# A change to a kernel

A Trainium2 kernel in raw Bass. Each change is traced through the code before it is run; then its result is given, and at the end why.

## The inputs

From the reference program:

~~~python
kernel_name = 'mk_adj_preln_d4_adj_r2_1e66c8'
~~~

The reference program's inputs, by name, type and shape:

~~~text
x: float32 [128, 64, 256]
adj: bool [128, 64, 64]
L0_gnn_Wq: float32 [256, 256]
L0_gnn_bq: float32 [256]
L0_gnn_Wk: float32 [256, 256]
L0_gnn_bk: float32 [256]
L0_gnn_Wv: float32 [256, 256]
L0_gnn_bv: float32 [256]
L0_gnn_Wo: float32 [256, 256]
L0_gnn_bo: float32 [256]
L1_gnn_Wq: float32 [256, 256]
L1_gnn_Wk: float32 [256, 256]
L1_gnn_Wv: float32 [256, 256]
L1_gnn_Wo: float32 [256, 256]
L1_gnn_bo: float32 [256]
L2_gnn_W: float32 [4, 256, 256]
L2_gnn_bW: float32 [4, 256]
L2_gnn_attn: float32 [4, 256, 256]
L2_gnn_A_w: float32 [256, 1024]
L2_gnn_fc_w: float32 [256, 256]
L2_gnn_g1_w: float32 [256, 256]
L2_gnn_g2_w: float32 [256, 256]
L2_gnn_gbias: float32 [256]
L3_gnn_map_w: float32 [256, 256]
L3_gnn_map_b: float32 [256]
L3_gnn_q_w: float32 [256, 256]
L3_gnn_q_b: float32 [256]
L3_gnn_k_w: float32 [256, 256]
L3_gnn_k_b: float32 [256]
L3_gnn_gcn_map_w: float32 [256, 256]
L3_gnn_gcn_map_b: float32 [256]
L3_gnn_gcn_W: float32 [32, 32]
~~~

## The kernel

This version passes the check below. Parts that the changes do not touch are left out, as marked.

~~~python
from contextlib import ExitStack
import numpy as np
import concourse.bass as bass
from concourse import mybir
ALU = mybir.AluOpType
ACT = mybir.ActivationFunctionType
AX = mybir.AxisListType
F32 = mybir.dt.float32
F32R = mybir.dt.float32r
BF16 = mybir.dt.bfloat16
U8 = mybir.dt.uint8
P = 128
S = 64
D = 256
KC = D // P
PAIRS = 2
TOK = PAIRS * P
NB = TOK // S
# ... lines 19 to 24 left out
        self.sem, self.per_group, self.base = sem, per_group, 0
# ... lines 26 to 29 left out
        self.reg, self.c, self.slot = reg, c, c % 2
    def back(self, k):
        return Group(self.reg, self.c - k)
    def times(self, n):
        return self.c * n if self.reg is None else self.reg * (2 * n) + self.c * n
    def exists(self, groups):
        return self.reg is not None or 0 <= self.c < groups
def after(eng, signal, g, k=None, apart=None):
    k = signal.per_group if k is None else k
    c = g.c
    if g.reg is None and c >= GROUPS:
        c, k = GROUPS - 1, signal.per_group
    const = signal.base + signal.per_group * c + k
    if g.reg is not None:
        eng.wait_ge(signal.sem, g.reg * (2 * signal.per_group) + const)
        if apart is not None:
            eng.sem_inc(apart.waits_passed.sem, 1)
    elif c >= 0:
        eng.wait_ge(signal.sem, const)
def after_dma(eng, signals, g, apart=None):
    signal = signals[g.slot]
    const = signal.base + 8 * (g.c - g.slot) + 16
    if g.reg is None:
        if g.c >= 0:
            eng.wait_ge(signal.sem, const)
    else:
        eng.wait_ge(signal.sem, g.reg * 16 + const)
        if apart is not None:
            eng.sem_inc(apart.waits_passed.sem, 1)
def run_steps(eng, step, groups, lag):
    head = (lag + 3) // 2 * 2
    body = (groups - head) // 2 * 2
    for s in range(head):
        step(Group(None, s))
    with eng.Fori(head // 2, (head + body) // 2) as i:
        step(Group(i, 0))
        step(Group(i, 1))
    for s in range(head + body, groups + lag):
        step(Group(None, s))
class Core:
    def __init__(self, nc, ctx, groups):
        self.nc, self.ctx, self.groups = nc, ctx, groups
# ... lines 72 to 74 left out
        self.ps = ctx.enter_context(nc.psum_tensor("banks", [P, 8, BANK], F32))
    def named_signal(self, name, per_group=1):
        if name not in self.signals:
            self.signals[name] = Signal(self.ctx.enter_context(self.nc.semaphore(name)), per_group)
# ... lines 79 to 100 left out
        self.sem = sem
# ... lines 102 to 109 left out
    def __init__(self, core, ctx, tag, x_dram, want_f32=False):
        nc = core.nc
        sb = lambda n, shape, dt=F32: ctx.enter_context(nc.sbuf_tensor(f"{tag}_{n}", shape, dt))
        self.core, self.nc, self.x_dram, self.want_f32 = core, nc, x_dram, want_f32
# ... lines 114 to 130 left out
        self.h_ready = s("ln_h_ready")
        self.hT_in_psum = s("hT_in_psum")
        self.hT_hi_ready = s("hT_hi_ready")
        self.hT_lo_ready = s("hT_lo_ready")
# ... lines 135 to 137 left out
        after(sp, self.h_ready, g.back(2), apart=self.core)
# ... lines 139 to 150 left out
        after(dve, self.stats_ready, g, apart=self.core)
# ... lines 152 to 179 left out
    def transpose(self, pe, g, bank):
        after(pe, self.h_ready, g)
        for c in range(KC):
            for p in range(PAIRS):
                last = self.nc.tensor.transpose(self.core.ps[:, bank, c * TOK + p * P:c * TOK + (p + 1) * P],
                                                self.h[:, g.slot, p, c * P:(c + 1) * P], self.core.ident)
        last.then_inc(self.hT_in_psum.sem, 1)
# ... lines 187 to 202 left out
def attention_layer(core, tag, x_dram, y_dram, adj, weights, biases, heads, static_mask):
    nc, ps, groups = core.nc, core.ps, core.groups
    HD = D // heads
    HPC = P // HD
    HH = heads // 2
    TP = BANK // (heads * S)
    NT = PAIRS // TP
    VW = HD + 1
    SCALE = float(HD) ** -0.5
# ... lines 212 to 214 left out
    with ctx:
        sb = lambda n, shape, dt=F32: ctx.enter_context(nc.sbuf_tensor(f"{tag}_{n}", shape, dt))
        ln = LayerNorm(core, ctx, tag, x_dram)
# ... lines 218 to 224 left out
        mask = sb("mask", [P, 2, PAIRS, S], BF16)
        q = sb("q", [P, 2, KC, TOK])
        k_bd = sb("k_bd", [P, 2, KC, NB, HPC, S])
        v_bd = sb("v_bd", [P, 2, PAIRS, 2, HH, 2, VW])
        shifted = sb("shifted", [P, 2, NT, TP * heads, S])
        prob = sb("prob", [P, 2, NT, TP * heads, S])
        smax = sb("smax", [P, 2, NT, TP * heads])
        probT = sb("probT", [P, 2, NT, TP * HH, P])
        rz = sb("rz", [P, 2, PAIRS, heads])
# ... lines 234 to 236 left out
        x_res = sb("x_res", [P, 2, PAIRS, D])
# ... lines 238 to 240 left out
        x_res_loaded, adj_loaded, y_stored = d("x_res_loaded"), d("adj_loaded"), d("y_stored")
        allowed_ready = s("allowed_ready")
        mask_ready = s("mask_ready")
        q_in_psum, k_in_psum, v_in_psum = s("q_in_psum"), s("k_in_psum"), s("v_in_psum")
        q_ready = s("q_ready")
        k_bd_act_ready, k_bd_dve_ready = s("k_bd_act_ready"), s("k_bd_dve_ready")
        v_act_ready, v_dve_ready = s("v_act_ready"), s("v_dve_ready")
        sfx = f"_of_{NT}"
        scores_in_psum = s("scores_in_psum" + sfx, NT)
        smax_ready = s("smax_ready" + sfx, NT)
        shifted_ready = s("shifted_ready" + sfx, NT)
        prob_ready = s("prob_ready" + sfx, NT)
        probT_in_psum = s("probT_in_psum" + sfx, NT)
        probT_ready = s("probT_ready" + sfx, NT)
        o_in_psum, rz_ready, o_ready = s("o_in_psum"), s("rz_ready"), s("o_ready")
        oT_in_psum, oT_hi_ready, oT_lo_ready = s("oT_in_psum"), s("oT_hi_ready"), s("oT_lo_ready")
        proj_in_psum, x_bo_ready, y_ready = s("proj_in_psum"), s("x_bo_ready"), s("y_ready")
# ... lines 258 to 267 left out
        B_HT = B_OT = 0
        B_Q, B_K, B_V, B_PROJ = 1, 2, 3, 3
        B_S, B_O = 4, 6
# ... lines 271 to 279 left out
        def _(sp):
# ... lines 281 to 286 left out
            def step(g):
# ... lines 288 to 304 left out
        def _(pool):
# ... lines 306 to 312 left out
            def step(g):
# ... lines 314 to 336 left out
        def _(act):
# ... lines 338 to 342 left out
            def step(g):
# ... lines 344 to 356 left out
                if c2.exists(groups):
                    for t in range(NT):
                        after(act, shifted_ready, c2, t + 1)
                        after(act, probT_in_psum, c2.back(2), t + 1)
                        nc.scalar.activation(prob[:, c2.slot, t], shifted[:, c2.slot, t], ACT.Exp,
                                             scale=SCALE).then_inc(prob_ready.sem, 1)
# ... lines 363 to 376 left out
                if b1.exists(groups):
                    after(act, k_in_psum, b1)
                    for hp in range(HPC // 2):
                        r0 = hp * HD
                        for c in range(KC):
                            src = ps[r0:r0 + HD, B_K, c * TOK:(c + 1) * TOK].rearrange("p (b t) -> p b t", b=NB)
                            dst = k_bd[r0:r0 + HD, b1.slot, c, :, hp, :]
                            if bk is not None:
                                last = nc.scalar.activation(dst, src, ACT.Identity, bias=b_col[r0:r0 + HD, 1, c:c + 1],
                                                            scale=1.0)
# ... lines 387 to 407 left out
        def _(dve):
# ... lines 409 to 415 left out
            def step(g):
                c2, b1, e = g.back(2), g.back(1), g.back(3)
                def softmax_shift(t):
                    bank = ps[:, B_S + t, :].rearrange("p (h t) -> p h t", t=S)
# ... lines 420 to 454 left out
                if b1.exists(groups):
                    after(dve, k_in_psum, b1)
                    after(dve, scores_in_psum, b1.back(2))
                    for hp in range(HPC // 2, HPC):
                        r0 = hp * HD
# ... lines 460 to 473 left out
                if c2.exists(groups):
                    bank = ps[:, B_O:B_O + PAIRS, 0:heads * VW].rearrange("q p (h e) -> q p h e", h=heads)
# ... lines 476 to 489 left out
        def _(pe):
# ... lines 491 to 493 left out
            ident_bf = core.ident_bf
            def weight(n):
                return (w_hi[:, n], w_lo[:, n])
            def project_T(n, src_hi, src_lo, bank):
                for oc in range(KC):
                    for c in range(KC):
                        last = mm3(nc, ps[:, bank, oc * TOK:(oc + 1) * TOK], weight(n), (src_hi, src_lo),
                                   c == 0, c == KC - 1,
                                   lambda w: w[:, c, oc * P:(oc + 1) * P], lambda a: a[:, c, :])
                return last
            def project(n, src_hi, src_lo, bank):
                for p in range(PAIRS):
                    for c in range(KC):
                        last = mm3(nc, ps[:, bank, p * D:(p + 1) * D], (src_hi, src_lo), weight(n),
                                   c == 0, c == KC - 1,
                                   lambda a: a[:, c, p * P:(p + 1) * P], lambda w: w[:, c, :])
                return last
            def step(g):
                c2, b1, e = g.back(2), g.back(1), g.back(3)
                if c2.exists(groups):
                    u = c2.slot
                    for t in range(NT):
# ... lines 516 to 546 left out
                        last.then_inc(scores_in_psum.sem, 1)
# ... lines 548 to 555 left out
                if b1.exists(groups):
# ... lines 557 to 559 left out
                    project_T(0, ln.hT_hi[:, b1.slot], ln.hT_lo[:, b1.slot], B_Q).then_inc(q_in_psum.sem, 1)
                if e.exists(groups):
# ... lines 562 to 565 left out
                    project(3, oT_hi[:, e.slot], oT_lo[:, e.slot], B_PROJ).then_inc(proj_in_psum.sem, 1)
                if b1.exists(groups):
                    after(pe, k_bd_act_ready, b1.back(1))
                    after(pe, k_bd_dve_ready, b1.back(1))
                    project_T(1, ln.hT_hi[:, b1.slot], ln.hT_lo[:, b1.slot], B_K).then_inc(k_in_psum.sem, 1)
# ... lines 571 to 581 left out
                if b1.exists(groups):
                    after(pe, y_ready, b1.back(2))
                    project(2, ln.hT_hi[:, b1.slot], ln.hT_lo[:, b1.slot], B_V).then_inc(v_in_psum.sem, 1)
                if c2.exists(groups):
# ... lines 586 to 597 left out
                    last.then_inc(o_in_psum.sem, 1)
# ... lines 599 to 619 left out
def load_constants(core, ctx, const):
# ... lines 621 to 624 left out
    core.ident_bf = ctx.enter_context(nc.sbuf_tensor("ident_bf", [P, P], BF16))
    core.static_mask = ctx.enter_context(nc.sbuf_tensor("static_mask", [P, ns], BF16))
    core.minus_half = ctx.enter_context(nc.sbuf_tensor("minus_half", [P, 16], F32))
    core.ident = c[:, 0:P]
    core.eye64 = c[:, P:P + S]
    core.not_eye64 = c[:, P + S:2 * P]
    core.same_batch = c[:, 2 * P:3 * P]
    loaded = core.once("constants_loaded")
    core.waits_passed = core.once("waits_passed")
    core.constants_ready = core.once("constants_ready")
# ... lines 635 to 644 left out
def gated_graph_layer(core, x_dram, y_dram, adj, w, b):
    nc, ps, groups = core.nc, core.ps, core.groups
    heads, HD = 8, D // 8
    HPC, HH = P // HD, heads // 2
    VW = HD + 1
    NT = PAIRS
    SCALE = float(HD) ** -0.5
    THRESHOLD = 0.1
    ctx = ExitStack()
    with ctx:
        sb = lambda n, shape, dt=F32: ctx.enter_context(nc.sbuf_tensor(f"l3_{n}", shape, dt))
        ln = LayerNorm(core, ctx, "l3", x_dram)
# ... lines 657 to 661 left out
        qk_bias = sb("qk_bias", [P, 2, KC])
# ... lines 663 to 665 left out
        mask = sb("mask", [P, 2, PAIRS, S], BF16)
        keep = sb("keep", [P, 2, PAIRS])
        q = sb("q", [P, 2, KC, TOK])
        k_bd = sb("k_bd", [P, 2, KC, NB, HPC, S])
        n_bd = sb("n_bd", [P, 2, KC, NB, HPC, S])
        nT = sb("nT", [P, 2, KC, TOK])
        v_bd = sb("v_bd", [P, 2, PAIRS, 2, HH, 2, VW])
        m = sb("m", [P, 2, PAIRS * heads, HD])
        m_sq = sb("m_sq", [P, 2, PAIRS * heads, HD])
# ... lines 675 to 678 left out
        shifted = sb("shifted", [P, 2, NT, heads, S])
        prob = sb("prob", [P, 2, NT, heads, S])
        linked = sb("linked", [P, 2, NT, heads, S])
        smax = sb("smax", [P, 2, NT, heads])
        z = sb("z", [P, 2, NT, heads])
        rz = sb("rz", [P, 2, NT, heads])
        kz = sb("kz", [P, 2, NT, heads])
        kzs = sb("kzs", [P, 2, NT, heads])
        den = sb("den", [P, 2, NT, heads])
        r_den = sb("r_den", [P, 2, NT, heads])
        factor = sb("factor", [P, 2, NT, heads])
        linkedT = sb("linkedT", [P, 2, NT, HH, P])
        t = sb("t", [P, 2, PAIRS, D])
        x_res = sb("x_res", [P, 2, PAIRS, D])
        y = sb("y", [P, 2, PAIRS, D])
        s, d = core.named_signal, core.named_dma_signal
        x_res_loaded, adj_loaded, y_stored = d("x_res_loaded"), d("adj_loaded"), d("y_stored")
        mask_ready, keep_ready = s("mask_ready"), s("keep_ready")
        q_in_psum, k_in_psum, sem_in_psum, m_in_psum = s("q_in_psum"), s("k_in_psum"), s("v_in_psum"), s("m_in_psum")
# ... lines 698 to 705 stand in the diff
        shifted_ready = s("shifted_ready_of_2", 2)
        prob_ready = s("prob_ready_of_2", 2)
        z_ready = s("z_ready", 2)
        cos_in_psum = s("cos_in_psum", 2)
# ... lines 710 to 723 stand in the diff
        hi_split = core.once("setup_hi_l3")
        preset = core.once("setup_preset_l3")
        made = core.once("setup_made_l3")
        PRESET, MADE = 5, 6
        W_MAP, W_QT, W_KT, W_MAPT, W_GMAP = range(5)
        block = ctx.enter_context(nc.Block())
        @block.sync
        def _(sp):
# ... lines 732 to 737 left out
            for i in range(HPC):
                sp.dma_start(block_w[i * HD:(i + 1) * HD, i * HD:(i + 1) * HD], w["gcn_WT"]).then_inc(w_loaded.sem, 16)
            def step(g):
                if g.exists(groups):
                    ln.load(sp, g)
                    after(sp, mask_ready, g.back(2), apart=core)
# ... lines 744 to 758 stand in the diff
        def _(pool):
            nc.gpsimd.memset(block_w[:], 0.0).then_inc(zeroed.sem, 1)
            nc.gpsimd.memset(k_bd[:], 0.0).then_inc(preset.sem, 1)
            nc.gpsimd.memset(n_bd[:], 0.0).then_inc(preset.sem, 1)
            nc.gpsimd.memset(v_bd[:], 0.0).then_inc(preset.sem, 1)
            pool.wait_ge(preset.sem, 3)
            nc.gpsimd.memset(v_bd[0:S, :, :, :, :, 0, HD:VW], 1.0).then_inc(preset.sem, 1)
            nc.gpsimd.memset(v_bd[S:P, :, :, :, :, 1, HD:VW], 1.0).then_inc(preset.sem, 1)
            core.wait_constants(pool)
            def step(g):
# ... lines 769 to 771 left out
                if b1.exists(groups):
                    u = b1.slot
                    after(pool, norm_cl_ready, b1)
                    after(pool, n_ready, b1.back(2))
                    nc.gpsimd.tensor_tensor(r_norm[:, u], norm_cl[:, u], core.minus_half[:, 0:PAIRS * heads],
                                            ALU.pow).then_inc(r_norm_ready.sem, 1)
                    after(pool, r_norm_ready, b1)
                    after(pool, nT_in_psum, b1.back(2))
                    nc.gpsimd.tensor_tensor(n[:, u], m[:, u], r_norm[:, u].unsqueeze(2).to_broadcast([P, PAIRS * heads, HD]),
                                            ALU.mult).then_inc(n_ready.sem, 1)
            run_steps(pool, step, groups, 1)
        @block.scalar
        def _(act):
            act.wait_ge(folded.sem, 1)
            for i, bank in ((0, 0), (1, 1), (3, 2)):
                nc.scalar.activation(w_hi[:, i], ps[:, bank, :].rearrange("p (c n) -> p c n", c=KC),
                                     ACT.Copy).then_inc(hi_split.sem, 1)
            nc.scalar.activation(w_hi[:, 2], w_stage[:, W_MAPT], ACT.Copy).then_inc(hi_split.sem, 1)
            core.wait_constants(act)
            act.wait_ge(preset.sem, PRESET)
# ... lines 792 to 812 stand in the diff
                    after(act, scores_in_psum, b1.back(2))
                    for c in range(KC):
# ... lines 815 to 846 stand in the diff
            dve.wait_ge(folded.sem, 1)
            for j, (i, bank) in enumerate(((0, 0), (1, 1), (3, 2))):
                dve.wait_ge(hi_split.sem, j + 1)
                nc.vector.tensor_tensor(w_lo[:, i], ps[:, bank, :].rearrange("p (c n) -> p c n", c=KC), w_hi[:, i],
# ... lines 851 to 853 left out
            nc.vector.tensor_tensor(qk_bias[:], ps[:, 3, 0:2 * KC].rearrange("p (a c) -> p a c", a=2), b_col[:, 1:3],
                                    ALU.add).then_inc(made.sem, 1)
            nc.vector.tensor_copy(sem_bias[:], ps[:, 4, 0:D]).then_inc(made.sem, 1)
            core.wait_constants(dve)
# ... lines 858 to 864 stand in the diff
                    after(dve, scores_in_psum, c2, i + 1)
                    nc.vector.reduce_max(smax[:, u, i], bank, AX.X).then_inc(smax_ready.sem, 1)
                    after(dve, smax_ready, c2, i + 1)
                    after(dve, prob_ready, c2.back(2), i + 1)
                    nc.vector.tensor_tensor(shifted[:, u, i], bank,
                                            smax[:, u, i].unsqueeze(2).to_broadcast([P, heads, S]),
                                            ALU.subtract).then_inc(shifted_ready.sem, 1)
# ... lines 872 to 897 stand in the diff
                    ln.statistics(dve, g, first=False)
                    after_dma(dve, adj_loaded, g)
                    after(dve, scores_in_psum, g.back(2))
# ... lines 901 to 933 stand in the diff
                        for par in range(2):
                            def of_parity(ap):
                                return ap.rearrange("q p (j a e) -> q p j a e", j=HH, a=2)[:, :, :, par, :]
                            r0 = bb * S
                            last = nc.vector.tensor_tensor(
                                v_bd[par * S:(par + 1) * S, u, :, bb, :, par, 0:HD],
                                of_parity(ps[r0:r0 + S, B_SEM, :].rearrange("q (p n) -> q p n", p=PAIRS)),
                                of_parity(sem_bias[r0:r0 + S].unsqueeze(1).to_broadcast([S, PAIRS, D])), ALU.add)
# ... lines 942 to 980 stand in the diff
            for i, wt in ((0, W_QT), (1, W_KT)):
                for jc in range(KC):
                    for c in range(KC):
                        nc.tensor.matmul(ps[:, i, jc * D:(jc + 1) * D], w_stage[:, W_MAP, c, jc * P:(jc + 1) * P],
# ... lines 985 to 993 left out
            for c in range(KC):
                last = nc.tensor.matmul(ps[:, 4, c * P:(c + 1) * P], b_col[:, 3, c:c + 1].to_broadcast([P, P]), block_w[:],
# ... lines 996 to 1002 left out
            def project_T(i, g, bank):
                for oc in range(KC):
                    for c in range(KC):
                        last = mm3(nc, ps[:, bank, oc * TOK:(oc + 1) * TOK], weight(i), (ln.hT_hi[:, g.slot], ln.hT_lo[:, g.slot]),
                                   c == 0, c == KC - 1, lambda a: a[:, c, oc * P:(oc + 1) * P], lambda a: a[:, c, :])
                return last
            def project(i, g, bank):
                for p in range(PAIRS):
                    for c in range(KC):
                        last = mm3(nc, ps[:, bank, p * D:(p + 1) * D], (ln.hT_hi[:, g.slot], ln.hT_lo[:, g.slot]), weight(i),
                                   c == 0, c == KC - 1, lambda a: a[:, c, p * P:(p + 1) * P], lambda a: a[:, c, :])
                return last
            def by_head(i, bank, stationary, moving, start, u):
                for bb in range(2):
                    pb = 2 * i + bb
                    for c in range(KC):
                        last = nc.tensor.matmul(ps[bb * S:(bb + 1) * S, bank, c * HPC * S:(c + 1) * HPC * S],
                                                stationary[:, u, c, pb * S:(pb + 1) * S], moving[:, u, c, pb],
                                                start=start and c == 0, stop=True, skip_group_check=True)
# ... lines 1022 to 1028 stand in the diff
                    after(pe, linked_ready, c2, 1)
                by_head(i, B_COS, nT, n_bd, True, c2.slot).then_inc(cos_in_psum.sem, 1)
            def transpose_linked(c2, i):
                after(pe, linked_ready, c2, i + 1)
                li = linked[:, c2.slot, i].rearrange("p h t -> p (h t)")
# ... lines 1034 to 1092 stand in the diff
                                last = nc.tensor.matmul(ps[bb * S:(bb + 1) * S, B_O + p, j * 2 * VW:(j + 1) * 2 * VW],
# ... lines 1094 to 1100 stand in the diff
    H = 4
    CH = H * KC
    WC = H * D + H
    THIRDS = ((0, 344), (344, 344), (688, WC - 688))
    ctx = ExitStack()
    with ctx:
# ... lines 1107 to 1116 left out
        ln = LayerNorm(core, ctx, "l2", x_dram, want_f32=True)
        adj_u8 = sb("adj_u8", [P, 2, PAIRS, S], U8)
        adj = sb("adj", [P, 2, PAIRS, S])
        gT = sb("gT", [P, H, KC, TOK])
# ... lines 1121 to 1124 left out
        cat_hi, cat_lo = sb("cat_hi", [P, CH, TOK], F32R), sb("cat_lo", [P, CH, TOK], F32R)
# ... lines 1126 to 1132 left out
        x_res = sb("x_res", [P, 2, PAIRS, D])
        y = sb("y", [P, 2, PAIRS, D])
        s, d = core.named_signal, core.named_dma_signal
        x_res_loaded, adj_loaded, y_stored = d("x_res_loaded"), d("adj_loaded"), d("y_stored")
# ... lines 1137 to 1141 left out
        scores_in_psum = s("scores_in_psum_of_1", 1)
# ... lines 1143 to 1147 left out
        yT_in_psum, y_ready = s("proj_in_psum"), s("y_ready")
# ... lines 1149 to 1153 left out
        B_HT = B_YT = 0
        B_G, B_WH, B_HF = (1, 2, 3, 1), (2, 3, 1, 2, 3, 1), 2
        B_S = B_GATE = 4
# ... lines 1157 to 1161 left out
        def _(sp):
            def step(g):
# ... lines 1164 to 1171 left out
                if r.exists(groups):
                    after(sp, y_ready, r.back(2), apart=core)
                    sp.dma_start(x_res[:, r.slot], tokens_of(x_dram, r)).then_inc(x_res_loaded[r.slot].sem, 16)
                e = g.back(3)
                if e.exists(groups):
                    after(sp, y_ready, e, apart=core)
                    sp.dma_start(tokens_of(y_dram, e), y[:, e.slot]).then_inc(y_stored[e.slot].sem, 16)
# ... lines 1179 to 1182 left out
        def _(pool):
            nc.gpsimd.memset(a_bd[:], 0.0).then_inc(zeroed.sem, 1)
            pool.wait_ge(zeroed.sem, 1)
            def step(g):
# ... lines 1187 to 1189 left out
                if c2.exists(groups):
                    after(pool, th_ready, c2)
                    after(pool, hp_in_psum, c2.back(1))
                    nc.gpsimd.tensor_tensor(a_bd[0:S, :, :, 0, :], th[0:S],
                                            adj[0:S, c2.slot].unsqueeze(2).to_broadcast([S, PAIRS, H, S]),
                                            ALU.mult).then_inc(a_pool_ready.sem, 1)
                if b1.exists(groups):
                    after_dma(pool, adj_loaded, b1)
                    after(pool, a_dve_ready, b1.back(2), apart=core)
                    nc.gpsimd.tensor_scalar(adj[:, b1.slot], adj_u8[:, b1.slot], 1.0, None,
                                            ALU.mult).then_inc(adj_ready.sem, 1)
# ... lines 1201 to 1209 left out
        def _(act):
            def step(g):
# ... lines 1212 to 1220 left out
                if c2.exists(groups):
# ... lines 1222 to 1228 left out
                    nc.scalar.activation(ha_hi[:], halves(B_HA), ACT.Copy).then_inc(ha_hi_ready.sem, 1)
                if b1.exists(groups):
# ... lines 1231 to 1234 left out
                    nc.scalar.activation(hf[:, b1.slot], halves(B_HF), ACT.Copy).then_inc(hf_hi_ready.sem, 1)
# ... lines 1236 to 1247 left out
        def _(dve):
            dve.wait_ge(zeroed.sem, 1)
            def step(g):
                c2, b1, e = g.back(2), g.back(1), g.back(3)
                def evacuate_g(h):
# ... lines 1253 to 1255 left out
                    nc.vector.tensor_tensor(gT[:, h], halves(B_G[h]), v_col[:, h].unsqueeze(2).to_broadcast([P, KC, TOK]),
                                            ALU.add).then_inc(g_ready.sem, 1)
                def evacuate_wh(i):
# ... lines 1259 to 1263 left out
                    nc.vector.tensor_tensor(wh[:, p, c0:c0 + n], ps[:, B_WH[i], 0:n], wh_bias[:, c0:c0 + n],
                                            ALU.add).then_inc(wh_ready.sem, 1)
# ... lines 1266 to 1272 left out
                if e.exists(groups):
# ... lines 1274 to 1276 left out
                    nc.vector.scalar_tensor_tensor(out=part[:], in0=gate[:], scalar=1.0, in1=diff[:], op0=ALU.add,
                                                   op1=ALU.mult).then_inc(blend_steps.sem, 1)
# ... lines 1279 to 1327 left out
        def _(pe):
            pe.wait_ge(zeroed.sem, 1)
            def step(g):
# ... lines 1331 to 1364 left out
                if c2.exists(groups):
# ... lines 1366 to 1369 left out
                    for p in range(PAIRS):
                        cols = slice(p * H * S, (p + 1) * H * S)
                        nc.tensor.matmul(ps[:, B_S, cols], core.same_batch[:],
                                         c_diag[:, p].rearrange("q h t -> q (h t)"), start=True, stop=False,
                                         skip_group_check=True)
                        for b in range(2):
                            t0 = p * P + b * S
                            for c in range(KC):
                                last = nc.tensor.matmul(ps[b * S:(b + 1) * S, B_S, cols], ln.hT[:, u, c, t0:t0 + S],
                                                        gT[:, :, c, t0:t0 + S], start=False, stop=True,
                                                        skip_group_check=True)
# ... lines 1381 to 1432 left out
def graph_attention_weights(core, w, g_w_hi, g_w_lo, wh_w_hi, wh_w_lo, aw_hi, aw_lo, sq_hi, sq_lo, v_col, wh_bias,
                            half_gbias):
    nc, ps = core.nc, core.ps
    H = 4
    CH = H * KC
    HD = H * D
# ... lines 1439 to 1546 left out
        core = Core(nc, ctx, GROUPS)
# ... lines 1548 to 1595 left out
~~~

## The check

Each version is built for the chip and then run in the instruction-level simulator with its race detector on. The run must end, and the outputs must be finite and agree with the reference within bounds. A version can fail by a data race, a semaphore race, a deadlock, NaN or inf, wrong values, a read of memory that it has not written, or a refusal by the build. The simulator fills memory that was never written with NaN and refuses most reads of bytes that still belong to an earlier tile.

## Change 1, to the kernel above

~~~diff
--- before.py
+++ after.py
@@ -698,8 +698,8 @@
         q_ready, m_ready, m_sq_ready = s("q_ready"), s("m_ready"), s("m_sq_ready")
         norm_sq_ready, norm_cl_ready, r_norm_ready = s("norm_sq_ready"), s("norm_cl_ready"), s("r_norm_ready")
         n_ready, nT_in_psum, nT_ready = s("n_ready"), s("nT_in_psum"), s("nT_ready")
-        n_bd_dve_ready = s("n_bd_dve_ready")
-        k_bd_act_ready, k_bd_dve_ready = s("k_bd_act_ready"), s("k_bd_dve_ready")
+        n_bd_ready = s("n_bd_ready")
+        k_bd_ready = s("k_bd_act_ready")
         sem_ready = s("v_dve_ready")
         scores_in_psum = s("scores_in_psum_of_2", 2)
         smax_ready = s("smax_ready_of_2", 2)
@@ -710,14 +710,15 @@
         linked_ready = s("linked_ready", 2)
         linkedT_in_psum = s("probT_in_psum_of_2", 2)
         linkedT_ready = s("probT_ready_of_2", 2)
-        o_in_psum, factor_steps, t_ready, y_ready = s("o_in_psum"), s("factor_steps", 6), s("o_ready"), s("y_ready")
+        kz_steps, factor_steps = s("kz_steps", 2), s("factor_steps", 4)
+        o_in_psum, t_ready, y_ready = s("o_in_psum"), s("o_ready"), s("y_ready")
         used = ln.used + ["x_res_loaded", "adj_loaded", "y_stored", "mask_ready", "keep_ready", "q_in_psum", "k_in_psum",
                           "v_in_psum", "m_in_psum", "q_ready", "m_ready", "m_sq_ready", "norm_sq_ready", "norm_cl_ready",
-                          "r_norm_ready", "n_ready", "nT_in_psum", "nT_ready", "n_bd_dve_ready", "k_bd_act_ready",
-                          "k_bd_dve_ready", "v_dve_ready", "scores_in_psum_of_2", "smax_ready_of_2", "shifted_ready_of_2",
+                          "r_norm_ready", "n_ready", "nT_in_psum", "nT_ready", "n_bd_ready", "k_bd_act_ready",
+                          "v_dve_ready", "scores_in_psum_of_2", "smax_ready_of_2", "shifted_ready_of_2",
                           "prob_ready_of_2", "z_ready", "cos_in_psum", "linked_ready", "probT_in_psum_of_2",
-                          "probT_ready_of_2", "o_in_psum", "factor_steps", "o_ready", "y_ready"]
-        B_HT, B_Q, B_K, B_M, B_SEM, B_S, B_COS, B_O = 0, 1, 2, 1, 2, 3, 5, 6
+                          "probT_ready_of_2", "o_in_psum", "kz_steps", "factor_steps", "o_ready", "y_ready"]
+        B_HT, B_Q, B_M, B_K, B_SEM, B_S, B_COS, B_O = 0, 1, 2, 1, 2, 3, 5, 6
         w_loaded = core.once("setup_loaded_l3")
         zeroed = core.once("setup_zeroed_l3")
         folded = core.once("setup_folded_l3")
@@ -744,15 +745,15 @@
                     after(sp, keep_ready, g.back(2), apart=core)
                     sp.dma_start(adj_u8[:, g.slot], adj[bass.ds(g.times(TOK), TOK), :]
                                  .rearrange("(p q) t -> q p t", q=P)).then_inc(adj_loaded[g.slot].sem, 16)
-                r = g.back(1)
+                r = g.back(2)
                 if r.exists(groups):
                     after(sp, y_ready, r.back(2), apart=core)
                     sp.dma_start(x_res[:, r.slot], tokens_of(x_dram, r)).then_inc(x_res_loaded[r.slot].sem, 16)
-                e = g.back(2)
+                e = g.back(3)
                 if e.exists(groups):
                     after(sp, y_ready, e, apart=core)
                     sp.dma_start(tokens_of(y_dram, e), y[:, e.slot]).then_inc(y_stored[e.slot].sem, 16)
-            run_steps(sp, step, groups, 2)
+            run_steps(sp, step, groups, 3)
             for e in (groups - 2, groups - 1):
                 after_dma(sp, y_stored, Group(None, e))
         @block.gpsimd
@@ -792,21 +793,19 @@
             act.wait_ge(made.sem, MADE)
             def step(g):
                 c2, b1 = g.back(2), g.back(1)
-                if c2.exists(groups):
-                    u = c2.slot
-                    after(act, nT_in_psum, c2)
-                    after(act, cos_in_psum, c2.back(2))
-                    for hp in range(HPC // 2):
-                        r0 = hp * HD
-                        nc.scalar.activation(n_bd[r0:r0 + HD, u, :, :, hp, :],
-                                             ps[r0:r0 + HD, B_HT, :].rearrange("p (c b t) -> p c b t", c=KC, b=NB), ACT.Copy)
-                    nc.scalar.activation(nT[0:S, u], ps[0:S, B_HT, :].rearrange("p (c t) -> p c t", c=KC),
-                                         ACT.Copy).then_inc(nT_ready.sem, 1)
-                    for i in range(NT):
-                        after(act, shifted_ready, c2, i + 1)
-                        after(act, linked_ready, c2.back(2), i + 1)
-                        after(act, z_ready, c2.back(2), i + 1)
-                        nc.scalar.activation(prob[:, u, i], shifted[:, u, i], ACT.Exp, scale=SCALE).then_inc(prob_ready.sem, 1)
+                def exponentials(i):
+                    after(act, shifted_ready, c2, i + 1)
+                    after(act, linked_ready, c2.back(2), i + 1)
+                    after(act, z_ready, c2.back(2), i + 1)
+                    nc.scalar.activation(prob[:, c2.slot, i], shifted[:, c2.slot, i], ACT.Exp,
+                                         scale=SCALE).then_inc(prob_ready.sem, 1)
+                def evacuate_linkedT(i):
+                    after(act, linkedT_in_psum, c2, i + 1)
+                    after(act, o_in_psum, c2.back(2))
+                    nc.scalar.activation(linkedT[:, c2.slot, i], ps[:, B_S + i, :].rearrange("p (j k) -> p j k", k=P),
+                                         ACT.Copy).then_inc(linkedT_ready.sem, 1)
+                if c2.exists(groups):
+                    exponentials(0)
                 if b1.exists(groups):
                     u = b1.slot
                     after(act, q_in_psum, b1)
@@ -815,32 +814,39 @@
                         last = nc.scalar.activation(q[:, u, c], ps[:, B_Q, c * TOK:(c + 1) * TOK], ACT.Identity,
                                                     bias=qk_bias[:, 0, c:c + 1], scale=1.0)
                     last.then_inc(q_ready.sem, 1)
+                if c2.exists(groups):
+                    exponentials(1)
+                    after(act, nT_in_psum, c2)
+                    after(act, cos_in_psum, c2.back(2))
+                    for hp in range(HPC):
+                        r0 = hp * HD
+                        last = nc.scalar.activation(
+                            n_bd[r0:r0 + HD, c2.slot, :, :, hp, :],
+                            ps[r0:r0 + HD, B_HT, :].rearrange("p (c b t) -> p c b t", c=KC, b=NB), ACT.Copy)
+                    last.then_inc(n_bd_ready.sem, 1)
+                if b1.exists(groups):
+                    after(act, m_ready, b1)
+                    after(act, norm_sq_ready, b1.back(2))
+                    nc.scalar.activation(m_sq[:, b1.slot], m[:, b1.slot], ACT.Square).then_inc(m_sq_ready.sem, 1)
                 if g.exists(groups):
                     ln.apply(act, g)
                 if b1.exists(groups):
-                    u = b1.slot
                     after(act, k_in_psum, b1)
-                    for hp in range(HPC // 2):
+                    for hp in range(HPC):
                         r0 = hp * HD
                         for c in range(KC):
                             last = nc.scalar.activation(
-                                k_bd[r0:r0 + HD, u, c, :, hp, :],
+                                k_bd[r0:r0 + HD, b1.slot, c, :, hp, :],
                                 ps[r0:r0 + HD, B_K, c * TOK:(c + 1) * TOK].rearrange("p (b t) -> p b t", b=NB),
                                 ACT.Identity, bias=qk_bias[r0:r0 + HD, 1, c:c + 1], scale=1.0)
-                    last.then_inc(k_bd_act_ready.sem, 1)
-                    after(act, m_ready, b1)
-                    after(act, norm_sq_ready, b1.back(2))
-                    nc.scalar.activation(m_sq[:, u], m[:, u], ACT.Square).then_inc(m_sq_ready.sem, 1)
-                if c2.exists(groups):
-                    u = c2.slot
-                    for i in range(NT):
-                        after(act, linkedT_in_psum, c2, i + 1)
-                        after(act, o_in_psum, c2.back(2))
-                        nc.scalar.activation(linkedT[:, u, i], ps[:, B_S + i, :].rearrange("p (j k) -> p j k", k=P),
-                                             ACT.Copy).then_inc(linkedT_ready.sem, 1)
+                    last.then_inc(k_bd_ready.sem, 1)
+                if c2.exists(groups):
+                    evacuate_linkedT(0)
                 if g.exists(groups):
                     after(act, sem_in_psum, g.back(2))
                     ln.evacuate_hi(act, g, B_HT)
+                if c2.exists(groups):
+                    evacuate_linkedT(1)
             run_steps(act, step, groups, 2)
         @block.vector
         def _(dve):
@@ -858,7 +864,7 @@
             dve.wait_ge(preset.sem, PRESET)
             dve.wait_ge(made.sem, MADE)
             def step(g):
-                c2, b1 = g.back(2), g.back(1)
+                c2, b1, e = g.back(2), g.back(1), g.back(3)
                 def softmax_shift(i):
                     u = c2.slot
                     bank = ps[:, B_S + i, :].rearrange("p (h t) -> p h t", t=S)
@@ -872,26 +878,33 @@
                 def link(i):
                     u = c2.slot
                     after(dve, prob_ready, c2, i + 1)
-                    after(dve, factor_steps, c2.back(2))
-                    nc.vector.reduce_sum(z[:, u, i], prob[:, u, i], AX.X).then_inc(z_ready.sem, 1)
                     after(dve, cos_in_psum, c2, i + 1)
                     after(dve, linkedT_in_psum, c2.back(2), i + 1)
                     nc.vector.scalar_tensor_tensor(
                         out=linked[:, u, i], in0=ps[:, B_COS, :].rearrange("p (h t) -> p h t", t=S), scalar=THRESHOLD,
                         in1=prob[:, u, i], op0=ALU.is_gt, op1=ALU.mult).then_inc(linked_ready.sem, 1)
                 if c2.exists(groups):
-                    u = c2.slot
-                    after(dve, nT_in_psum, c2)
-                    after(dve, cos_in_psum, c2.back(2))
-                    for hp in range(HPC // 2, HPC):
-                        r0 = hp * HD
-                        nc.vector.tensor_copy(n_bd[r0:r0 + HD, u, :, :, hp, :],
-                                              ps[r0:r0 + HD, B_HT, :].rearrange("p (c b t) -> p c b t", c=KC, b=NB))
-                    nc.vector.tensor_copy(nT[S:P, u], ps[S:P, B_HT, :].rearrange("p (c t) -> p c t", c=KC)).then_inc(
-                        n_bd_dve_ready.sem, 1)
                     softmax_shift(0)
                 if g.exists(groups):
                     ln.statistics(dve, g, first=True)
+                if e.exists(groups):
+                    u = e.slot
+                    bank = ps[:, B_O:B_O + PAIRS, 0:heads * VW].rearrange("q p (h e) -> q p h e", h=heads)
+                    after(dve, kz_steps, e)
+                    after(dve, o_in_psum, e)
+                    nc.vector.tensor_tensor(kzs[:, u], bank[:, :, :, HD], kz[:, u], ALU.mult).then_inc(factor_steps.sem, 1)
+                    after(dve, factor_steps, e, 1)
+                    nc.vector.tensor_scalar(den[:, u], kzs[:, u], 1.0, None, ALU.add).then_inc(factor_steps.sem, 1)
+                    after(dve, factor_steps, e, 2)
+                    nc.vector.reciprocal(r_den[:, u], den[:, u]).then_inc(factor_steps.sem, 1)
+                    after(dve, factor_steps, e, 3)
+                    nc.vector.tensor_tensor(factor[:, u], kz[:, u], r_den[:, u], ALU.mult).then_inc(factor_steps.sem, 1)
+                    after(dve, factor_steps, e)
+                    for p in range(PAIRS):
+                        last = nc.vector.tensor_tensor(
+                            t[:, u, p].rearrange("q (h e) -> q h e", h=heads), bank[:, p, :, 0:HD],
+                            factor[:, u, p].unsqueeze(2).to_broadcast([P, heads, HD]), ALU.mult)
+                    last.then_inc(t_ready.sem, 1)
                 if c2.exists(groups):
                     softmax_shift(1)
                 if g.exists(groups):
@@ -901,33 +914,46 @@
                     nc.vector.tensor_scalar(mask[:, g.slot], adj_u8[:, g.slot], -MASKED, None,
                                             ALU.mult).then_inc(mask_ready.sem, 1)
                 if c2.exists(groups):
-                    link(0)
-                if b1.exists(groups):
-                    after(dve, k_in_psum, b1)
-                    after(dve, scores_in_psum, b1.back(2))
-                    for hp in range(HPC // 2, HPC):
-                        r0 = hp * HD
-                        last = nc.vector.tensor_tensor(
-                            k_bd[r0:r0 + HD, b1.slot, :, :, hp, :],
-                            ps[r0:r0 + HD, B_K, :].rearrange("p (c b t) -> p c b t", c=KC, b=NB),
-                            qk_bias[r0:r0 + HD, 1].unsqueeze(2).unsqueeze(3).to_broadcast([HD, KC, NB, S]), ALU.add)
-                    last.then_inc(k_bd_dve_ready.sem, 1)
+                    after(dve, nT_in_psum, c2)
+                    after(dve, cos_in_psum, c2.back(2))
+                    nc.vector.tensor_copy(nT[:, c2.slot], ps[:, B_HT, :].rearrange("p (c t) -> p c t", c=KC)).then_inc(
+                        nT_ready.sem, 1)
+                if b1.exists(groups):
                     after(dve, m_in_psum, b1)
                     after(dve, n_ready, b1.back(2))
                     nc.vector.tensor_tensor(m[:, b1.slot].rearrange("q (p h) e -> q p (h e)", p=PAIRS),
                                             ps[:, B_M, :].rearrange("q (p n) -> q p n", p=PAIRS),
                                             m_bias[:].unsqueeze(1).to_broadcast([P, PAIRS, D]), ALU.add).then_inc(m_ready.sem, 1)
-                if c2.exists(groups):
-                    link(1)
+                if e.exists(groups):
+                    after(dve, t_ready, e)
+                    after_dma(dve, x_res_loaded, e)
+                    after_dma(dve, y_stored, e.back(2))
+                    nc.vector.scalar_tensor_tensor(out=y[:, e.slot], in0=t[:, e.slot], scalar=0.0, in1=x_res[:, e.slot],
+                                                   op0=ALU.max, op1=ALU.add).then_inc(y_ready.sem, 1)
                 if g.exists(groups):
                     ln.shifts(dve, g)
+                if c2.exists(groups):
+                    for i in range(NT):
+                        after(dve, prob_ready, c2, i + 1)
+                        after(dve, kz_steps, c2.back(2))
+                        nc.vector.reduce_sum(z[:, c2.slot, i], prob[:, c2.slot, i], AX.X).then_inc(z_ready.sem, 1)
                 if b1.exists(groups):
                     u = b1.slot
                     after(dve, m_sq_ready, b1)
                     nc.vector.reduce_sum(norm_sq[:, u], m_sq[:, u], AX.X).then_inc(norm_sq_ready.sem, 1)
+                if c2.exists(groups):
+                    link(0)
+                if b1.exists(groups):
+                    u = b1.slot
                     after(dve, norm_sq_ready, b1)
                     after(dve, r_norm_ready, b1.back(2))
                     nc.vector.tensor_scalar(norm_cl[:, u], norm_sq[:, u], 1e-16, None, ALU.max).then_inc(norm_cl_ready.sem, 1)
+                if c2.exists(groups):
+                    u = c2.slot
+                    after(dve, z_ready, c2)
+                    nc.vector.reciprocal(rz[:, u], z[:, u]).then_inc(kz_steps.sem, 1)
+                if b1.exists(groups):
+                    u = b1.slot
                     after(dve, sem_in_psum, b1)
                     after(dve, o_in_psum, b1.back(2))
                     for bb in range(2):
@@ -942,39 +968,19 @@
                     last.then_inc(sem_ready.sem, 1)
                 if c2.exists(groups):
                     u = c2.slot
-                    bank = ps[:, B_O:B_O + PAIRS, 0:heads * VW].rearrange("q p (h e) -> q p h e", h=heads)
-                    steps = [0]
-                    def factor_step(ins):
-                        steps[0] += 1
-                        ins.then_inc(factor_steps.sem, 1)
-                        after(dve, factor_steps, c2, steps[0])
-                    after(dve, z_ready, c2)
-                    factor_step(nc.vector.reciprocal(rz[:, u], z[:, u]))
+                    link(1)
+                    after(dve, kz_steps, c2, 1)
                     after(dve, keep_ready, c2)
-                    factor_step(nc.vector.tensor_tensor(kz[:, u], rz[:, u], keep[:, u].unsqueeze(2).to_broadcast(
-                        [P, NT, heads]), ALU.mult))
-                    after(dve, o_in_psum, c2)
-                    factor_step(nc.vector.tensor_tensor(kzs[:, u], bank[:, :, :, HD], kz[:, u], ALU.mult))
-                    factor_step(nc.vector.tensor_scalar(den[:, u], kzs[:, u], 1.0, None, ALU.add))
-                    factor_step(nc.vector.reciprocal(r_den[:, u], den[:, u]))
-                    factor_step(nc.vector.tensor_tensor(factor[:, u], kz[:, u], r_den[:, u], ALU.mult))
-                    for p in range(PAIRS):
-                        last = nc.vector.tensor_tensor(
-                            t[:, u, p].rearrange("q (h e) -> q h e", h=heads), bank[:, p, :, 0:HD],
-                            factor[:, u, p].unsqueeze(2).to_broadcast([P, heads, HD]), ALU.mult)
-                    last.then_inc(t_ready.sem, 1)
-                    after(dve, t_ready, c2)
-                    after_dma(dve, x_res_loaded, c2)
-                    after_dma(dve, y_stored, c2.back(2))
-                    nc.vector.scalar_tensor_tensor(out=y[:, u], in0=t[:, u], scalar=0.0, in1=x_res[:, u],
-                                                   op0=ALU.max, op1=ALU.add).then_inc(y_ready.sem, 1)
-                if g.exists(groups):
-                    after(dve, factor_steps, g.back(2))
+                    after(dve, factor_steps, c2.back(2))
+                    nc.vector.tensor_tensor(kz[:, u], rz[:, u], keep[:, u].unsqueeze(2).to_broadcast([P, NT, heads]),
+                                            ALU.mult).then_inc(kz_steps.sem, 1)
+                if g.exists(groups):
+                    after(dve, kz_steps, g.back(2))
                     nc.vector.tensor_scalar(keep[:, g.slot], adj_u8[:, g.slot, :, 0], -1.0, 1.0, ALU.mult,
                                             ALU.add).then_inc(keep_ready.sem, 1)
                     after(dve, sem_in_psum, g.back(2))
                     ln.evacuate_lo(dve, g, B_HT)
-            run_steps(dve, step, groups, 2)
+            run_steps(dve, step, groups, 3)
         @block.tensor
         def _(pe):
             pe.wait_ge(w_loaded.sem, 16 * (10 + HPC))
@@ -1022,7 +1028,7 @@
                 return last
             def cosines(c2, i):
                 after(pe, nT_ready, c2)
-                after(pe, n_bd_dve_ready, c2)
+                after(pe, n_bd_ready, c2)
                 if i == 0:
                     after(pe, linked_ready, c2.back(1))
                 else:
@@ -1034,59 +1040,24 @@
                 for j in range(HH):
                     last = nc.tensor.transpose(ps[:, B_S + i, j * P:(j + 1) * P], li[:, j * P:(j + 1) * P], core.ident)
                 last.then_inc(linkedT_in_psum.sem, 1)
+            def scores(c2, i):
+                after(pe, mask_ready, c2)
+                after(pe, q_ready, c2)
+                after(pe, k_bd_ready, c2)
+                after(pe, linkedT_ready, c2.back(1), i + 1)
+                nc.tensor.matmul(ps[:, B_S + i, :], core.ident_bf[:],
+                                 mask[:, c2.slot, i].unsqueeze(1).to_broadcast([P, heads, S]),
+                                 start=True, stop=False, skip_group_check=True)
+                by_head(i, B_S + i, q, k_bd, False, c2.slot).then_inc(scores_in_psum.sem, 1)
             def step(g):
-                c2, b1 = g.back(2), g.back(1)
-                if c2.exists(groups):
-                    u = c2.slot
-                    after(pe, n_ready, c2)
-                    after(pe, ln.hT_lo_ready, c2.back(-1))
-                    nn = n[:, u].rearrange("q (p h) e -> q p (h e)", p=PAIRS)
-                    for c in range(KC):
-                        for p in range(PAIRS):
-                            last = nc.tensor.transpose(ps[:, B_HT, c * TOK + p * P:c * TOK + (p + 1) * P],
-                                                       nn[:, p, c * P:(c + 1) * P], core.ident)
-                    last.then_inc(nT_in_psum.sem, 1)
-                    for i in range(NT):
-                        after(pe, mask_ready, c2)
-                        after(pe, q_ready, c2)
-                        after(pe, k_bd_act_ready, c2)
-                        after(pe, k_bd_dve_ready, c2)
-                        after(pe, linkedT_ready, c2.back(1), i + 1)
-                        nc.tensor.matmul(ps[:, B_S + i, :], core.ident_bf[:],
-                                         mask[:, u, i].unsqueeze(1).to_broadcast([P, heads, S]),
-                                         start=True, stop=False, skip_group_check=True)
-                        by_head(i, B_S + i, q, k_bd, False, u).then_inc(scores_in_psum.sem, 1)
-                if b1.exists(groups):
-                    after(pe, ln.hT_hi_ready, b1)
-                    after(pe, ln.hT_lo_ready, b1)
-                    after(pe, m_ready, b1.back(1))
-                    project_T(0, b1, B_Q).then_inc(q_in_psum.sem, 1)
-                if c2.exists(groups):
-                    cosines(c2, 0)
-                if b1.exists(groups):
-                    after(pe, sem_ready, b1.back(1))
-                    project_T(1, b1, B_K).then_inc(k_in_psum.sem, 1)
-                    after(pe, q_ready, b1)
-                    project(2, b1, B_M).then_inc(m_in_psum.sem, 1)
-                if c2.exists(groups):
-                    cosines(c2, 1)
-                    transpose_linked(c2, 0)
-                if b1.exists(groups):
-                    after(pe, k_bd_act_ready, b1)
-                    after(pe, k_bd_dve_ready, b1)
-                    project(3, b1, B_SEM).then_inc(sem_in_psum.sem, 1)
-                if c2.exists(groups):
-                    transpose_linked(c2, 1)
-                if g.exists(groups):
-                    after(pe, ln.h_ready, g)
-                    after(pe, nT_ready, g.back(2))
-                    after(pe, n_bd_dve_ready, g.back(2))
-                    ln.transpose(pe, g, B_HT)
-                if c2.exists(groups):
-                    u = c2.slot
-                    after(pe, linkedT_ready, c2)
-                    after(pe, sem_ready, c2)
-                    after(pe, t_ready, c2.back(1))
+                c2, b1, e = g.back(2), g.back(1), g.back(3)
+                if c2.exists(groups):
+                    scores(c2, 0)
+                if e.exists(groups):
+                    u = e.slot
+                    after(pe, linkedT_ready, e)
+                    after(pe, sem_ready, e)
+                    after(pe, t_ready, e.back(1))
                     for p in range(PAIRS):
                         for bb in range(2):
                             for j in range(HH):
@@ -1094,7 +1065,43 @@
                                                         linkedT[:, u, p, j, bb * S:(bb + 1) * S], v_bd[:, u, p, bb, j],
                                                         start=True, stop=True, skip_group_check=True)
                     last.then_inc(o_in_psum.sem, 1)
-            run_steps(pe, step, groups, 2)
+                if c2.exists(groups):
+                    scores(c2, 1)
+                if b1.exists(groups):
+                    after(pe, ln.hT_hi_ready, b1)
+                    after(pe, ln.hT_lo_ready, b1)
+                    after(pe, k_bd_ready, b1.back(1))
+                    project_T(0, b1, B_Q).then_inc(q_in_psum.sem, 1)
+                if c2.exists(groups):
+                    after(pe, n_ready, c2)
+                    after(pe, ln.hT_lo_ready, c2.back(-1))
+                    nn = n[:, c2.slot].rearrange("q (p h) e -> q p (h e)", p=PAIRS)
+                    for c in range(KC):
+                        for p in range(PAIRS):
+                            last = nc.tensor.transpose(ps[:, B_HT, c * TOK + p * P:c * TOK + (p + 1) * P],
+                                                       nn[:, p, c * P:(c + 1) * P], core.ident)
+                    last.then_inc(nT_in_psum.sem, 1)
+                if b1.exists(groups):
+                    after(pe, sem_ready, b1.back(1))
+                    project(2, b1, B_M).then_inc(m_in_psum.sem, 1)
+                    after(pe, q_ready, b1)
+                    project_T(1, b1, B_K).then_inc(k_in_psum.sem, 1)
+                if c2.exists(groups):
+                    cosines(c2, 0)
+                if b1.exists(groups):
+                    after(pe, m_ready, b1)
+                    project(3, b1, B_SEM).then_inc(sem_in_psum.sem, 1)
+                if c2.exists(groups):
+                    cosines(c2, 1)
+                    transpose_linked(c2, 0)
+                if g.exists(groups):
+                    after(pe, ln.h_ready, g)
+                    after(pe, nT_ready, g.back(2))
+                    after(pe, n_bd_ready, g.back(2))
+                    ln.transpose(pe, g, B_HT)
+                if c2.exists(groups):
+                    transpose_linked(c2, 1)
+            run_steps(pe, step, groups, 3)
     core.end_layer(used)
 def graph_attention_layer(core, x_dram, y_dram, w):
     nc, ps, groups = core.nc, core.ps, core.groups
~~~

### Trace

1. The diff, hunk by hunk.
- 698: `n_bd_dve_ready` becomes `n_bd_ready`; `k_bd_ready` is the semaphore `k_bd_act_ready`; `k_bd_dve_ready` leaves this layer.
- 710: new `kz_steps` (2 per group), `factor_steps` 6 to 4; `B_K` 2 to 1, `B_M` 1 to 2. Bank 1 holds Q then K, bank 2 holds M then SEM.
- 744: SP loads `x_res` at `g.back(2)`, stores `y` at `g.back(3)`, lag 3.
- 793, 814: ACT reordered; it writes all of `n_bd` and `k_bd` (`range(HPC)`, HPC = 4), and no longer `nT`.
- 864 to 983: DVE gets stage `e = g.back(3)` (factor chain, `t`, `y`); copies all 128 partitions of `nT` from `B_HT`; the `z` sums leave `link`; lag 3.
- 1028 to 1104: PE reordered, O matmuls move to stage `e`, lag 3.

2. `run_steps`. Lag 3 gives `head = (3 + 3) // 2 * 2 = 6`; lag 2 gives 4. In the DVE loop the deepest reference is `e.back(2)`, group 6 − 5 = 1 on the first trip, so no constant goes negative. The tail runs to `groups + 2`, where `e = groups − 1`. ACT keeps lag 2 and its deepest stage is `c2`, so it still covers every group. GROUPS is left out.

3. Semaphore counts per group. `kz_steps`: the `rz` reciprocal and the `kz` product, 2, as declared. `factor_steps`: `kzs`, `den`, `r_den`, `factor`, 4, as declared. `n_bd_ready`, `k_bd_ready`, `nT_ready`: one each. Do shared names clash with other layers? `k_bd_dve_ready` is gone from `used` and is no longer incremented here; `n_bd_ready` and `kz_steps` are in `used`. The counts agree.

4. Bank 0 (`B_HT`), readers of the transposed `n`. PE step g writes it and increments `nT_in_psum`. ACT then runs `after(act, nT_in_psum, c2)`, `after(act, cos_in_psum, c2.back(2))` and four activations reading `ps[r0:r0 + HD, B_HT, :]` for r0 = 0, 32, 64, 96: all four quadrants. DVE runs the same two waits and `tensor_copy(nT[:, c2.slot], ps[:, B_HT, :]...)`: partitions 0 to 127. Before the change ACT read `hp` 0, 1 and `ps[0:S]` (partitions 0 to 63), DVE read `hp` 2, 3 and `ps[S:P]` (64 to 127), so the quadrants were disjoint. Now both engines read the same bank and the same quadrants.

5. Is there an order between those reads? First trip, step 2, `c2` = group 0, slot 0. ACT before the `n_bd` copies: `exponentials(0)` waits `shifted_ready` ≥ base + 1, the q evacuation, `exponentials(1)` waits `shifted_ready` ≥ base + 2. Both shifts come before the `nT` copy in DVE's step, so ACT learns nothing about that copy. DVE before the `nT` copy: `scores_in_psum`, `smax_ready`, `prob_ready` of `c2.back(2)`, `ln.statistics`, `adj_loaded`, `nT_in_psum`. None of the printed waits is `n_bd_ready`. The body of `ln.statistics` is left out; it concerns group g, whose `ln.apply` on ACT stands after the `n_bd` copies and cannot be its precondition. No ACT wait names `nT_ready`; only PE waits on it, in `cosines` and before `ln.transpose`. Both engines are released by the same increment of `nT_in_psum`. The Trainium skill, "PSUM — Partial Sum Buffer", states that two engines on one bank × quadrant at once collide, a ScalarE read with a VectorE read included, and that readers get wrong data. So these two reads are unordered on every group from group 0.

6. Bank 0, other phases. The `n` transpose at step g waits `ln.hT_lo_ready` of `c2.back(-1)` = g − 1, and `hT_hi_ready` of b1 was awaited just before it, ahead of `project_T(0, ...)`. `ln.transpose` waits `nT_ready` and `n_bd_ready` of g − 2, covering both readers of step 4. The bodies of `evacuate_hi` and `evacuate_lo` are left out. PE's writes are guarded on both sides.

7. Bank 1. Q of b1 waits `k_bd_ready` of `b1.back(1)`; K waits `q_ready` of b1. ACT alone reads it, after `q_in_psum` and `k_in_psum`. Is `k_bd` overwritten under the scores of b1 − 2? ACT's `after(act, scores_in_psum, b1.back(2))` before the q evacuation comes earlier in the same step and closes that.

8. Bank 2. M waits `sem_ready` of `b1.back(1)`, SEM waits `m_ready` of b1; DVE alone reads. `v_bd` of b1 waits `o_in_psum` of b1 − 2 = g − 3, issued early in PE step g. Ordered.

9. Banks 3, 4, 5. `scores(c2, i)` waits `linkedT_ready` of c2 − 1, count i + 1, produced late in ACT step g − 1. `transpose_linked` waits `linked_ready` i + 1; `link(i)` waited `prob_ready`, which follows `shifted_ready`, so DVE's score reads are done. ACT's read follows `linkedT_in_psum`. `cosines` waits `linked_ready` before rewriting bank 5. The `linkedT` slot waits `o_in_psum` of c2 − 2 = g − 4, from step g − 1.

10. Banks 6, 7 and stage `e`. O for e waits `t_ready` of e − 1, made in DVE step g − 1. DVE's chain waits `kz_steps` full and `o_in_psum`, then each factor step. `kz` rewrite waits `factor_steps` of `c2.back(2)`. `z` rewrite waits `kz_steps` of `c2.back(2)`; `keep` of g waits `kz_steps` of g − 2, issued just above. `rz` of group c + 2 follows the `kz_steps` wait in the `z` loop. `t` of e + 2 against the `y` read of e: same engine, two steps apart, and SP's and PE's chains are not needed beyond the many waited DVE instructions between; a minor risk only. `x_res` for r waits `y_ready` of r − 2, and `y` waits `y_stored` of `e.back(2)`.

11. Deadlock, middle trip g = 6. PE: scores(4,0); O(3); scores(4,1); Q(5); `n` transpose(4), with `n_ready`(4) from Pool step 5; M(5); K(5) needs `q_ready`(5) from ACT after `exponentials(0)`, available. `cosines(4,0)` needs DVE's `nT` copy, which follows the factor chain (needs O(3), issued) and ACT's `n_bd`. SEM needs `m_ready`, next on DVE. `cosines(4,1)` needs `link(0)`, behind `m_sq_ready` (ACT, after `n_bd`) and `y`(3), whose `x_res`(3) came in SP step 5. `transpose_linked(4,0)`, `ln.transpose(6)` after `ln.apply` and `ln.shifts`, then `transpose_linked(4,1)` after `link(1)`, which precedes `evacuate_lo`. ACT's `evacuate_hi` precedes `evacuate_linkedT(1)` in the same order as PE. SP step 6: `keep_ready`(4), `y_ready`(2), `y_ready`(3); DVE step 6 needs `adj_loaded`(6) first, issued first on SP. No cycle.

12. Operand legality. ACT reads at start partitions 64 and 96 with 32 partitions, bias on the same partitions as source and destination; the DVE copy has one PSUM input, fp32. SBUF use is unchanged; two semaphores added net of removals is at most one more.

13. Weighing. Counts, SBUF slots and PE's bank writes close, and no cycle appears. The one fault followed to its end is step 5: ACT's `n_bd` copies and DVE's `nT` copy read bank 0 on the same quadrants with no semaphore between them, on every schedule, first for group 0 of the gated graph layer. The forecast is a PSUM bank conflict reported as a data race; a pass would need the check to let two reads go unordered.

Verdict before the run: it fails with a data race (chance of passing: 14 in 100).

### Result

The version failed with a data race.

~~~text
PsumBankConflict: PSUM bank conflict (core 0): DVE READ(banks) and the earlier Activation READ(banks) both use PSUM bank 0, partitions 0-31, and nothing orders them: the earlier instruction is Activation instruction #1390 and engine DVE is only synchronized with Activation instructions through #1385.
Prior Instruction I-7256 : ACT Activation wait:S[nT_in_psum]>=1 out=[dt.float32@l3_n_bd_set:[[4096, 32], [256, 8], [1, 64]]] in=[dt.float32@banks_set:[[4096, 32], [1, 512]], 0, 1, 0] func=ActivationFunctionType.Copy 
Current Instruction I-7599 : DVE TensorCopy wait:S[nT_in_psum]>=1 out=[dt.float32@l3_nT_set:[[1024, 128], [1, 512]]] in=[dt.float32@banks_set:[[4096, 128], [1, 512]]]  update:S[nT_ready]++1
~~~

## Trying a fix

Step 5 of the trace found it. I-7256 is ACT's `n_bd` copy for `r0 = 0`, I-7599 is DVE's 128-partition `nT` copy; both wait only `nT_in_psum` >= 1 and read bank 0, partitions 0-31. DVE needs ACT's last copy, whose signal is `n_bd_ready`; ACT comes first in the message.

~~~diff
--- before.py
+++ after.py
@@ -916,4 +916,5 @@
                 if c2.exists(groups):
                     after(dve, nT_in_psum, c2)
+                    after(dve, n_bd_ready, c2)
                     after(dve, cos_in_psum, c2.back(2))
                     nc.vector.tensor_copy(nT[:, c2.slot], ps[:, B_HT, :].rearrange("p (c t) -> p c t", c=KC)).then_inc(
~~~

`n_bd_ready` is incremented by the fourth copy, so the wait orders all of ACT's reads of bank 0 before DVE's. ACT reaches it after `exponentials(1)`, whose shifts precede the `nT` copy on DVE, and `m_sq` stands after it, so no cycle closes. Counts and SBUF stay as they are. Other banks of the gated graph layer have one reader at a time in the printed code. The remaining risk is a fault that this first stop hid, likely in left-out lines. Chance of passing: 86 in 100.

The patched version passed the check.

The pass confirms that the missing order was the fault, and that no second one hid behind it in this check; the patched version was not run on a chip. The wait cures it, at the price of the overlap of the two reads: DVE's `nT` copy now stands behind all four ACT copies. A wait on `nT_ready` before ACT's copies, in place of this one, would order the same reads the other way round; it was not run. The wait that was added also makes PE's `n_bd_ready` waits redundant by the code, since `nT_ready` now follows that signal; no run tested their removal.

## Why change 1 failed

The rule is in the Trainium skill, "PSUM — Partial Sum Buffer": two engines must not access one bank and quadrant at once, reads included. A chip would raise a collision error and return wrong data if the reads overlap in time (not run). Before the change both engines also read this bank unordered, but the partition split between ACT and DVE fell on a quadrant boundary.

The trace in hindsight. The forecast of a data race was right, for the real cause: steps 4 and 5 set out the overlap in quadrants and the missing wait. Step 2 is wrong to the letter in "no constant goes negative": in the loop `const` itself can fall below zero, as for `kz_steps` of `e` with a base of 0, and what stays positive is its sum with the register's part. Steps 5 and 6 rested in part on the left-out bodies of `ln.statistics`, `evacuate_hi` and `evacuate_lo`. The message settles that DVE had no order on the `n_bd` copy. The `t` reuse that step 10 calls a minor risk also stands in the patched version, where the check did not object: before it writes `t` of e + 2, DVE has waited on `t_ready` of e + 1, which a DVE instruction issued after the `y` read of e increments.

To carry over. When a change redistributes the evacuation of a PSUM bank between ScalarE and VectorE, list the 32-partition quadrants each engine reads. Two accesses of one bank by different engines, reads included, need disjoint quadrants or an order between them; being released by the same semaphore gives none.
